# A change to a kernel

A Trainium2 kernel in raw Bass. Each change is traced through the code before it is run; then its result is given, and at the end why.

## The inputs

From the reference program:

~~~python
kernel_name = 'mk_early_fusion_d2_tok_img768_r4_1d703c'
~~~

The reference program's inputs, by name, type and shape:

~~~text
x: float32 [32, 3, 128, 128]
txt: float32 [32, 32, 192]
L0_tok_weight: float32 [192, 3, 16, 16]
L0_tok_move_bias: float32 [3]
L0_attn_Wq: float32 [192, 192]
L0_attn_bq: float32 [192]
L0_attn_Wk: float32 [192, 192]
L0_attn_bk: float32 [192]
L0_attn_Wv: float32 [192, 192]
L0_attn_bv: float32 [192]
L0_attn_Wo: float32 [192, 192]
L0_attn_bo: float32 [192]
L0_ffn_slots: float32 [64, 192]
L0_ffn_scale: float32 [64]
L0_ffn_fc1_weight: float32 [64, 192, 768]
L0_ffn_fc1_bias: float32 [64, 768]
L0_ffn_fc2_weight: float32 [64, 768, 192]
L0_ffn_fc2_bias: float32 [64, 192]
L0_ffn_norm_weight: float32 [192]
L1_attn_Wq: float32 [192, 192]
L1_attn_Wk: float32 [192, 192]
L1_attn_Wv: float32 [192, 192]
L1_ffn_Wr: float32 [192, 8]
L1_ffn_W1: float32 [8, 192, 768]
L1_ffn_b1: float32 [8, 768]
L1_ffn_W2: float32 [8, 768, 192]
L1_ffn_b2: float32 [8, 192]
~~~

## The kernel

This version passes the check below. Parts that the changes do not touch are left out, as marked.

~~~python
from contextlib import ExitStack
import itertools
import math
import numpy as np
import concourse.bass as bass
from concourse import mybir
F32 = mybir.dt.float32
BF16 = mybir.dt.bfloat16
F32R = mybir.dt.float32r
ALU = mybir.AluOpType
ACT = mybir.ActivationFunctionType
AX = mybir.AxisListType
# ... lines 13 to 57 left out
def item(eng, sem, b, per=1):
    eng.wait_ge(sem, b * per + per)
def reused(eng, sem, b, depth, per=1):
    if not isinstance(b, int) or b >= depth:
        eng.wait_ge(sem, b * per - (depth - 1) * per)
# ... lines 63 to 95 left out
def build(nc, A):
    with ExitStack() as ctx:
        g = Prog(nc)
        def sem(name):
            return ctx.enter_context(nc.semaphore(name))
        def sb(name, shape, dt=F32):
            return ctx.enter_context(nc.sbuf_tensor(name, shape, dt))
        g.ident = sb("ident", [128, 128])
# ... lines 104 to 106 left out
        g.s_const = sem("s_const")
# ... lines 108 to 114 left out
        g.s_a1 = sem("s_a1")
# ... lines 116 to 121 left out
        g.s_e, g.s_hi, g.s_lo, g.s_top, g.s_b1r = (sem(n) for n in ("s_e", "s_hi", "s_lo", "s_top", "s_b1r"))
        g.s_x = [sem(f"s_x{i}") for i in range(NX)]
        g.s_add = sem("s_add")
        g.s_ring = [sem(f"s_ring{i}") for i in range(NU)]
# ... lines 126 to 160 left out
    at = 0
# ... lines 162 to 240 left out
def attention0(nc, A, g):
# ... lines 242 to 251 left out
    with ExitStack() as ctx:
        def sem(name):
            return g.phase_sem("a_" + name)
        def sb(name, shape, dt=F32):
            return ctx.enter_context(nc.sbuf_tensor("a_" + name, shape, dt))
# ... lines 257 to 285 left out
        assert sum(sizes) <= (NU - 1) * UNIT
# ... lines 287 to 292 left out
        s_we, s_ones, s_wsign, s_wabs, s_sfps, s_sf = (
            sem(n) for n in ("we", "ones", "wsign", "wabs", "sfps", "sf"))
        s_x = [sem(f"x{c}") for c in range(NCH)]
        s_txt = [sem(f"txt{c}") for c in range(NCH)]
        s_sign, s_row, s_edge, s_tile, s_out, s_est, s_lnv, s_lnl, s_lnr, s_nmr = (
            sem(n) for n in ("sign", "row", "edge", "tile", "out", "est", "lnv", "lnl", "lnr", "nmr"))
        s_w, s_slw = g.s_w0, g.s_slw
        s_set, s_vset = sem("set"), sem("vset")
        s_xn, s_bo, s_xTp, s_xTs, s_qp, s_kp, s_vp, s_qs, s_ks, s_vs = (
            sem(n) for n in ("xn", "bo", "xTp", "xTs", "qp", "kp", "vp", "qs", "ks", "vs"))
        s_sc, s_mx, s_sub, s_exp, s_sum = (sem(n) for n in ("sc", "mx", "sub", "exp", "sum"))
        s_pTp, s_pTs, s_oTp, s_oTs, s_op, s_res, s_st, s_mv = (
            sem(n) for n in ("pTp", "pTs", "oTp", "oTs", "op", "res", "st", "mv"))
        s_sl, s_slT, s_mid, s_spread, s_ln = (sem(n) for n in ("sl", "slT", "mid", "spread", "ln"))
        (s_u, s_sq, s_scales, s_raw, s_lg, s_lgT, s_cmx, s_csub, s_cexp, s_csum, s_crs, s_c,
         s_dmx, s_dsub, s_dexp, s_dsum, s_drs, s_d, s_dTp, s_dTs, s_cTp, s_cTs, s_yp, s_ys) = (
             sem(n) for n in ("u", "sq", "scales", "raw", "lg", "lgT", "cmx", "csub", "cexp", "csum", "crs", "c",
# ... lines 310 to 350 left out
        def _(sp):
# ... lines 352 to 354 left out
            for c in range(NCH):
# ... lines 356 to 358 left out
                if c == 0:
                    sp.dma_start(g.ident[:, :], A["ident"]).then_inc(g.s_const, 16)
# ... lines 361 to 369 left out
        def _(pool):
# ... lines 371 to 386 left out
            def norm_input(b):
                pool.wait_ge(s_nmr, b // SPC + 1)
                if b >= 2:
                    pool.wait_ge(s_xTp, b - 1)
# ... lines 391 to 395 left out
            def centre(b):
                pool.wait_ge(s_mv, b + 1)
                if b >= NU_ROWS:
                    pool.wait_ge(s_yp, (b - NU_ROWS) // CH + 1)
                    pool.wait_ge(s_xTp, b - NU_ROWS + LAG + 1)
# ... lines 401 to 430 left out
        def _(act):
# ... lines 432 to 459 left out
            def x_copy(t):
                first, past = (0 if t < B else 2), (4 if t >= LAG else 2)
                act.wait_ge(s_xTp, t + 1)
# ... lines 463 to 512 left out
            def y_copy(q):
                act.wait_ge(s_yp, q + 1)
                act.activation(g.yT[:, :, :, chunk(q)].rearrange("p k s b -> p b k s"), b_y(q), ACT.Copy).then_inc(s_ys, 1)
# ... lines 516 to 544 left out
        def _(v):
# ... lines 546 to 563 left out
            def divide(b):
# ... lines 565 to 567 left out
                v.transpose(turned[:, :, :, :].rearrange("p r n lane -> p (r n lane)"),
                            bank_oT.rearrange("p r t -> p (r t)")).then_inc(s_sum, 1)
                v.wait_ge(s_sum, 3 * b + 1)
                v.reciprocal(recip[:, :, :], turned[:, :, :, DH]).then_inc(s_sum, 1)
                v.wait_ge(s_sum, 3 * b + 2)
                v.tensor_tensor(packed[:, :, 0:NG, :], turned[:, :, :, 0:DH].rearrange("p r n d -> p n r d"),
                                recip[:, :, :].rearrange("p r n -> p n r").unsqueeze(3).broadcast_to([128, TB, NG, DH]),
                                ALU.mult).then_inc(s_sum, 1)
                v.wait_ge(s_sum, 3 * b + 3)
# ... lines 577 to 692 left out
        def _(pe):
# ... lines 694 to 712 left out
            for k in range(2):
                mm = pe.transpose(slT_ps[:, k, :], sl[:, k * HALF:(k + 1) * HALF], g.ident[0:NS, 0:NS])
# ... lines 715 to 718 left out
            def transposes(t):
# ... lines 720 to 727 left out
                for k in range(2):
                    if t < B:
                        mm = pe.transpose(bank_x[:, k, :], xn[:, t % 2, k * HALF:(k + 1) * HALF], g.ident[0:T, 0:T])
                for k in range(2):
                    if t >= LAG:
                        mm = pe.transpose(bank_x[:, 2 + k, :], u[:, (t - LAG) % NU_ROWS, k * HALF:(k + 1) * HALF],
                                          g.ident[0:T, 0:T])
                mm.then_inc(s_xTp, 1)
# ... lines 736 to 766 left out
            def turn(r):
                def stage(b):
# ... lines 769 to 774 left out
                    for j in range(HG):
                        mm = pe.transpose(bank_pT(b, r)[:, j * T:(j + 1) * T], p[:, b % 2, r * HG + j, :], g.ident[0:T, 0:T])
# ... lines 777 to 819 left out
            def transpose_logits(q):
                pe.wait_ge(s_lg, q + 1)
                for n in range(CH):
                    mm = pe.transpose(b_lgT(q)[:, n, :], lg[:, q % 2, n, :], g.ident[0:T, 0:T])
                mm.then_inc(s_lgT, 1)
            def turn_dispatch(q):
# ... lines 826 to 828 left out
                else:
                    pe.wait_ge(s_dsub, q + 1)
                    if q >= 1:
                        pe.wait_ge(s_ys, q)
                for n in range(CH):
                    mm = pe.transpose(b_dT(q)[:, n, :], dm[:, n, :], g.ident[0:NS, 0:NS])
                mm.then_inc(s_dTp, 1)
            def turn_combine(q):
# ... lines 837 to 841 left out
                for n in range(CH):
                    for r in range(2):
                        mm = pe.matmul(b_cT(q)[64 * r:64 * r + 64, n, :], lg[:, q % 2, n, :], g.ident[0:T, 0:T],
# ... lines 845 to 893 left out
        def sb(name, shape, dt=F32):
            return ctx.enter_context(nc.sbuf_tensor("m_" + name, shape, dt))
# ... lines 896 to 898 left out
def slot_ffn(nc, A, g):
    with ExitStack() as ctx:
        def sem(name):
            return g.phase_sem("f_" + name)
        def sb(name, shape, dt=F32):
            return ctx.enter_context(nc.sbuf_tensor("f_" + name, shape, dt))
# ... lines 905 to 909 left out
        s_y2T = sem("y2T")
        s_b1, s_b2, s_h1, s_hid_a, s_hid_v, s_hTp, s_hb, s_gelu, s_y2p, s_y2s = (
            sem(n) for n in ("b1", "b2", "h1", "hid_a", "hid_v", "hTp", "hb", "gelu", "y2p", "y2s"))
# ... lines 913 to 917 left out
        def _(sp):
            sp.dma_start(b1[:, :, :, :], A["slot_b1"].rearrange("p (g k c) -> p g k c", g=NGR, k=NCK)).then_inc(s_b1, 16)
            for quad in range(4):
                sp.dma_start(g.y2[32 * quad:32 * quad + 32, :, :], A["fc2_b"][quad].unsqueeze(0).broadcast_to(
                    [B, HALF, SH])).then_inc(s_b2, 16)
            for u in range(NU, NGR * PER):
                gr, part = ORDER[u - NU]
                if part < 2:
                    sp.wait_ge(s_h1, 2 * gr + 2)
# ... lines 927 to 931 left out
        def _(act):
            def evacuate(gr):
                for n in range(2):
                    act.wait_ge(s_h1, 2 * gr + n + 1)
                    if gr >= 1:
                        act.wait_ge(s_hTp, 3 * gr)
# ... lines 938 to 949 left out
        def _(v):
            def evacuate(gr):
                for n in range(2):
                    v.wait_ge(s_h1, 2 * gr + n + 1)
                    if gr >= 1:
                        v.wait_ge(s_hTp, 3 * gr)
                    v.tensor_copy(hid[:, 1, n * N2:(n + 1) * N2], b_h[n][1]).then_inc(s_hid_v, 1)
            def add_bias(gr):
                for q in range(3):
                    v.wait_ge(s_hTp, 3 * gr + q + 1)
# ... lines 960 to 965 left out
            def y_copy(gr):
                v.wait_ge(s_y2p, 2 * gr + 2)
                if gr == 0:
                    v.wait_ge(s_b2, 4 * 16)
# ... lines 970 to 981 left out
        def _(pe):
# ... lines 983 to 986 left out
            def first(gr):
# ... lines 988 to 991 left out
                for n in range(2):
# ... lines 993 to 999 left out
                    mm.then_inc(s_h1, 1)
            def turn(gr):
                pe.wait_ge(s_hid_a, 2 * gr + 2)
                pe.wait_ge(s_hid_v, 2 * gr + 2)
                for q in range(3):
                    if gr >= 1:
                        pe.wait_ge(s_hb, 3 * (gr - 1) + q + 1)
                    for m in range(4):
                        r, k = (4 * q + m) // FC, (4 * q + m) % FC
                        mm = pe.transpose(b_hT[q][:, 128 * m:128 * (m + 1)], hid[:, r, 128 * k:128 * (k + 1)], g.ident[:, :])
                    mm.then_inc(s_hTp, 1)
# ... lines 1011 to 1031 left out
def attention1(nc, A, g):
    with ExitStack() as ctx:
        def sem(name):
            return g.phase_sem("b_" + name)
        def sb(name, shape, dt=F32):
            return ctx.enter_context(nc.sbuf_tensor("b_" + name, shape, dt))
# ... lines 1038 to 1050 left out
        s_keep, s_hTp, s_hTs, s_gp, s_gs, s_ones = (
            sem(n) for n in ("keep", "hTp", "hTs", "gp", "gs", "ones"))
        (s_xTp, s_xTs, s_qk, s_v, s_vs, s_ra, s_rot, s_rTp, s_rTs, s_sc, s_msk, s_mx, s_nm, s_exp, s_rs,
         s_pTp, s_pTs, s_o, s_res, s_st, s_ln) = (sem(n) for n in (
             "xTp", "xTs", "qk", "v", "vs", "ra", "rot", "rTp", "rTs", "sc", "msk", "mx", "nm", "exp", "rs",
# ... lines 1056 to 1070 left out
        s_cmm, s_cres, s_cst, s_lnv, s_lnl, s_lnr, s_meanp, s_means, s_wc = (
            sem(n) for n in ("cmm", "cres", "cst", "lnv", "lnl", "lnr", "meanp", "means", "wc"))
# ... lines 1073 to 1084 left out
        def _(v):
# ... lines 1086 to 1126 left out
            def residual(b, i):
                item(v, s_rs, b)
                item(v, s_o, b)
                reused(v, s_hTp, b, 4)
# ... lines 1131 to 1173 left out
        def _(act):
            def x_copy(b, i):
                item(act, s_xTp, b)
# ... lines 1177 to 1195 left out
            def h_copy(b, i):
                item(act, s_hTp, b)
# ... lines 1198 to 1230 left out
        def _(pe):
# ... lines 1232 to 1249 left out
            def transpose_x(b, i):
                item(pe, s_cres, b)
                reused(pe, s_xTs, b, 1)
                for k in range(2):
                    mm = pe.transpose(b_x[:, k, :], g.h[:, b, k * HALF:(k + 1) * HALF], g.ident[0:T, 0:T])
                mm.then_inc(s_xTp, 1)
            def transpose_qk(b, i):
                item(pe, s_rot, b)
                reused(pe, s_rTs, b, 1)
                for m in range(4):
                    mm = pe.transpose(b_rT[:, m, :], ra[:, i % 2, m * HALF:(m + 1) * HALF], g.ident[0:T, 0:T])
                mm.then_inc(s_rTp, 1)
            def transpose_p(b, i):
                item(pe, s_exp, b)
                reused(pe, s_pTs, b, 1)
                pe.transpose(b_pT, p[:, i % 2, :], g.ident[0:T, 0:T]).then_inc(s_pTp, 1)
# ... lines 1266 to 1287 left out
            def turn_h(b, i):
# ... lines 1289 to 1291 left out
                for k in range(2):
                    mm = pe.transpose(b_hT[:, k, :], hn[:, i, k * HALF:(k + 1) * HALF], g.ident[0:T, 0:T])
                mm.then_inc(s_hTp, 1)
# ... lines 1295 to 1304 left out
def route(nc, A, g):
    with ExitStack() as ctx:
        def sem(name):
            return g.phase_sem("r1_" + name)
        def sb(name, shape, dt=F32):
            return ctx.enter_context(nc.sbuf_tensor("r1_" + name, shape, dt))
        iota, padrow, before, tokid = g.iota, g.padrow, g.before, g.tokid
# ... lines 1312 to 1315 left out
        key, oh, both, cnt, cum, zero, tef, lst = carve(g.late, (
            [T, B, NE], [T, 2, B, NE], [T, B, NE], [T, NE, B], [T, NE, B], [128, DX], [T, NTILES], [128, 2, NTILES]))
# ... lines 1318 to 1328 left out
        s_b1, s_b1h, s_b1l = sem("b1"), sem("b1h"), sem("b1l")
# ... lines 1330 to 1334 left out
        s_h, s_zero, s_norm, s_tab = (sem(n) for n in ("h", "zero", "norm", "tab"))
        s_ones, s_v, s_d, s_ex, s_both, s_pre, s_occ, s_info, s_ohp, s_part, s_chi, s_clo, s_list = (
            sem(n) for n in ("ones", "v", "d", "ex", "both", "pre", "occ", "info", "ohp", "part", "chi", "clo", "list"))
# ... lines 1338 to 1358 left out
        def _(pool):
# ... lines 1360 to 1365 left out
            pool.wait_ge(g.s_top, sum(p[0] for p in g.pieces))
# ... lines 1367 to 1413 left out
                link(v.scalar_tensor_tensor(key[:, :, :], key[:, :, :], -float(NE), experts, ALU.mult, ALU.add))
                link(v.tensor_reduce(place[:, 0, :], key[:, :, :], AX.X, ALU.min))
                link(v.tensor_tensor(oh[:, k, :, :], key[:, :, :], wide(place[:, 0, :], NE), ALU.is_equal))
                if k == 0:
                    link(v.scalar_tensor_tensor(lg2[:, :, :], oh[:, 0, :, :], -1e30, g.lg[:, :, :], ALU.mult, ALU.add))
            v.tensor_tensor(ex[:, :], m[:, 1, :], m[:, 0, :], ALU.subtract).then_inc(s_d, 1)
            v.tensor_tensor(both[:, :, :], oh[:, 0, :, :], oh[:, 1, :, :], ALU.add).then_inc(s_both, 1)
            v.wait_ge(s_ex, 1)
            link(v.tensor_scalar(c[:, 1, :], ex[:, :], 1.0, None, ALU.add))
            link(v.reciprocal(c[:, 0, :], c[:, 1, :]))
            link(v.tensor_tensor(c[:, 1, :], ex[:, :], c[:, 0, :], ALU.mult))
            v.wait_ge(s_pre, 1)
            link(v.tensor_copy(cnt[:, :, :], b_cnt))
            link(v.tensor_tensor_scan(cum[:, :, :].rearrange("p e b -> p (e b)"), ones[:, :],
                                      cnt[:, :, :].rearrange("p e b -> p (e b)"), 0.0, ALU.mult, ALU.add))
            upto_, n_, tiles, ctiles, shift = (e8[:, i, :] for i in range(5))
            start = e8[:, 5, :]
            link(v.tensor_copy(upto_, cum[:, :, B - 1]))
            link(v.memset(start, 0.0))
            link(v.tensor_copy(e8[:, 5, 1:NE], e8[:, 0, 0:NE - 1]))
            link(v.tensor_tensor(n_, upto_, start, ALU.subtract))
            link(v.tensor_scalar(tiles, n_, 1.0 / 128, 127.0 / 128 - 0.5 + 1.0 / 256, ALU.mult, ALU.add))
            link(v.tensor_scalar(tiles, tiles, MAGIC, None, ALU.add))
            link(v.tensor_scalar(tiles, tiles, -MAGIC, None, ALU.add))
            link(v.tensor_tensor_scan(ctiles, ones[:, 0:NE], tiles, 0.0, ALU.mult, ALU.add))
            link(v.tensor_tensor(shift, ctiles, tiles, ALU.subtract))
            link(v.scalar_tensor_tensor(shift, shift, 128.0, start, ALU.mult, ALU.subtract))
            link(v.tensor_tensor(pos[:, :, :], cum[:, :, :], cnt[:, :, :], ALU.subtract))
            link(v.tensor_tensor(pos[:, :, :], b_intra, pos[:, :, :], ALU.add))
            link(v.tensor_tensor(pos[:, :, :], pos[:, :, :], wide(shift, B), ALU.add))
            for k in range(2):
                link(v.tensor_tensor(key[:, :, :], pos[:, :, :].rearrange("p e b -> p b e"), oh[:, k, :, :], ALU.mult))
                link(v.tensor_reduce(place[:, k, :], key[:, :, :], AX.X, ALU.add))
            link(v.tensor_scalar(tile[:, :, :], place[:, :, :], 1.0 / 128, -0.5 + 1.0 / 256, ALU.mult, ALU.add))
            link(v.tensor_scalar(tile[:, :, :], tile[:, :, :], MAGIC, None, ALU.add))
            link(v.tensor_scalar(tile[:, :, :], tile[:, :, :], -MAGIC, None, ALU.add))
            link(v.scalar_tensor_tensor(row[:, :, :], tile[:, :, :], -128.0, place[:, :, :], ALU.mult, ALU.add))
            flat = lambda x: x[:, :, :].rearrange("p k b -> p (k b)")
            v.tensor_copy(c_hi[:, :, :], c[:, :, :]).then_inc(s_chi, 1)
            v.wait_ge(s_chi, 1)
            v.tensor_tensor(c_lo[:, :, :], c[:, :, :], c_hi[:, :, :].bitcast(F32), ALU.subtract).then_inc(s_clo, 1)
            for q in range(NP):
                cols = slice(PART * q, PART * q + PART)
                if q >= 2:
                    v.wait_ge(s_part, q - 1)
                v.tensor_tensor(info[:, q % 2, :, 0, :], iota[0:T, 0:NTILES].unsqueeze(1).broadcast_to([T, PART, NTILES]),
                                wide(flat(tile)[:, cols], NTILES), ALU.is_equal).then_inc(s_occ, 1)
                v.tensor_tensor(ohp[:, q % 2, :, :], iota[0:T, :].unsqueeze(1).broadcast_to([T, PART, 128]),
                                wide(flat(row)[:, cols], 128), ALU.is_equal).then_inc(s_ohp, 1)
                v.wait_ge(s_occ, q + 1)
                v.tensor_tensor(info[:, q % 2, :, 2, :], info[:, q % 2, :, 0, :].bitcast(F32),
                                wide(flat(c_hi)[:, cols].bitcast(F32), NTILES), ALU.mult).then_inc(s_ohp, 1)
            link(v.tensor_tensor(tge[:, :, :], wide(iota[0:T, 0:NTILES], NE),
                                 ctiles.unsqueeze(1).broadcast_to([T, NTILES, NE]), ALU.is_ge))
            link(v.tensor_reduce(tef[:, :], tge[:, :, :], AX.X, ALU.add))
            link(v.tensor_scalar(g.te[0:T, :], tef[:, :], float(NE - 1), None, ALU.min))
            v.wait_ge(s_list, 1)
            link(v.tensor_copy(lst[:, 0, :], b_list[:, 0, :]))
            link(v.scalar_tensor_tensor(lst[:, 1, :], lst[:, 0, :], padrow[:, 1:2], b_list[:, 1, :], ALU.mult, ALU.add))
            link(v.tensor_scalar(g.idx[:, :], lst[:, 1, :], padrow[:, 0:1], None, ALU.add))
            link(v.tensor_copy(g.cw[:, :], b_list[:, 2, :]))
            link(v.tensor_tensor(g.cw[:, :], b_list[:, 3, :], g.cw[:, :], ALU.add))
        @block.tensor
        def _(pe):
            pe.wait_ge(s_both, 1)
            flat = both[:, :, :].rearrange("p b e -> p e b")
            pe.matmul(b_intra, before[:, :], flat, start=True, stop=True)
            pe.matmul(b_cnt, ones[:, 0:T], flat, start=True, stop=True).then_inc(s_pre, 1)
            for q in range(NP):
                pe.wait_ge(s_ohp, 2 * q + 2)
                pe.wait_ge(s_info, 2 * q + 2)
                for j in range(PART):
                    mm = pe.matmul(b_list, ohp[:, q % 2, j, :], info[:, q % 2, j, :, :], start=(q == 0 and j == 0),
                                   stop=(q == NP - 1 and j == PART - 1))
                mm.then_inc(s_list if q == NP - 1 else s_part, 1)
def expert_tiles(nc, A, g):
    with ExitStack() as ctx:
        def sem(name):
            return g.phase_sem("x_" + name)
        def sb(name, shape, dt=F32):
            return ctx.enter_context(nc.sbuf_tensor("x_" + name, shape, dt))
        N2 = F // 2
        xg = sb("xg", [128, NX, DX])
        one = sb("one", [128, 128])
        x_hi = sb("x_hi", [128, 2, 128], F32R)
        x_lo = sb("x_lo", [128, 2, 128], F32R)
        hid = sb("hid", [128, F])
        h_hi = sb("h_hi", [128, FC, 128], F32R)
        h_lo = sb("h_lo", [128, FC, 128], F32R)
        b2 = sb("b2", [128, NE, D])
        ys = sb("ys", [128, 2, D])
        (s_b2, s_mem, s_one, s_lo_v, s_sum, s_xTp, s_xh, s_xl, s_h1, s_r0, s_r1, s_hTp, s_hh, s_hl, s_y, s_ya, s_ys) = (
            sem(n) for n in ("b2", "mem", "one", "lo_v", "sum", "xTp", "xh", "xl", "h1", "r0", "r1", "hTp", "hh", "hl", "y", "ya",
                             "ys"))
        s_x, s_add = g.s_x, g.s_add
        b_x = g.ps[:, 0, 0:256].rearrange("p (k t) -> p k t", k=2)
        b_h = [g.ps[:, 1 + n, 0:N2] for n in range(2)]
        b_hT = [g.ps[:, 3 + n, 0:3 * 128].rearrange("p (k t) -> p k t", k=3) for n in range(2)]
        b_y = [g.ps[:, 5 + i, 0:2 * D].rearrange("p (two d) -> p two d", two=2) for i in range(2)]
        n_early = len(g.pieces)
        on_pool = [n for n in range(len(g.late_pieces)) if n % 2 == 1]
        on_vector = [n for n in range(len(g.late_pieces)) if n % 2 == 0]
        block = ctx.enter_context(nc.Block())
        @block.sync
        def _(sp):
# ... lines 1519 to 1528 stand in the diff
                        pool.wait_ge(s_xTp, t - NX + 1)
# ... lines 1530 to 1535 stand in the diff
                        _, full, hi, lo = g.late_pieces[n]
                        pool.tensor_tensor(lo, full, hi.bitcast(F32), ALU.subtract).then_inc(g.s_lo, 1)
                i = t - 4
                if i >= 0:
                    pool.wait_ge(s_ys, i + 1)
                    if i >= 1:
                        pool.wait_ge(s_add, 16 * i)
                    pool.indirect_dma_start(out=A["out"][:, :],
                                            out_offset=bass.IndirectOffsetOnAxis(ap=g.idx[:, i:i + 1], axis=0),
                                            in_=ys[:, i % 2, :], in_offset=None, compute_op=ALU.add).then_inc(s_add, 16)
            pool.wait_ge(s_add, 16 * NTILES)
        @block.scalar
        def _(act):
            def x_copy(i, u):
                item(act, s_xTp, i)
                reused(act, s_h1, i, 1, 2)
                act.activation(x_hi[:, :, :], b_x, ACT.Copy).then_inc(s_xh, 1)
            def relu(i, u):
                reused(act, s_hTp, i, 1, 2)
                act.wait_ge(s_h1, i * 2 + 1)
                act.activation(hid[:, 0:N2], b_h[0], ACT.Relu).then_inc(s_r0, 1)
            def turn_copy(i, u):
                reused(act, s_y, i, 1)
                for n in range(2):
                    act.wait_ge(s_hTp, i * 2 + n + 1)
                    act.activation(h_hi[:, 3 * n:3 * n + 3, :], b_hT[n], ACT.Copy).then_inc(s_hh, 1)
            def weigh(i, u):
                item(act, s_ya, i)
                act.activation(ys[:, u % 2, :], ys[:, u % 2, :], ACT.Copy,
                               scale=g.cw[:, bass.ds(i, 1)]).then_inc(s_ys, 1)
            steps(act, NTILES, [(relu, 1), (x_copy, 0), (turn_copy, 1), (weigh, 2)])
        @block.vector
        def _(v):
            for n in on_vector:
                v.wait_ge(g.s_hi, n_early + n + 1)
                _, full, hi, lo = g.late_pieces[n]
                v.tensor_tensor(lo, full, hi.bitcast(F32), ALU.subtract).then_inc(s_lo_v, 1)
            v.wait_ge(s_b2, 16)
            def x_rest(i, u):
                item(v, s_xh, i)
                v.tensor_tensor(x_lo[:, 0, :], b_x[:, 0, :], x_hi[:, 0, :].bitcast(F32), ALU.subtract)
                v.tensor_tensor(x_lo[0:64, 1, :], b_x[0:64, 1, :], x_hi[0:64, 1, :].bitcast(F32),
                                ALU.subtract).then_inc(s_xl, 1)
            def relu(i, u):
                reused(v, s_hTp, i, 1, 2)
                v.wait_ge(s_h1, i * 2 + 2)
                v.tensor_scalar(hid[:, N2:F], b_h[1], 0.0, None, ALU.max).then_inc(s_r1, 1)
            def turn_rest(i, u):
                for n in range(2):
                    v.wait_ge(s_hh, i * 2 + n + 1)
                    v.tensor_tensor(h_lo[:, 3 * n:3 * n + 3, :], b_hT[n], h_hi[:, 3 * n:3 * n + 3, :].bitcast(F32),
                                    ALU.subtract).then_inc(s_hl, 1)
            def add_bias(i, u):
                e = v.value_load(g.te[0:1, bass.ds(i, 1)], min_val=0, max_val=NE - 1)
                item(v, s_y, i)
                if not isinstance(i, int) or i >= 2:
                    v.wait_ge(s_add, i * 16 - 16)
                v.tensor_tensor(ys[:, u % 2, :].unsqueeze(1), b_y[u % 2][:, 0, :].unsqueeze(1), b2[:, bass.ds(e, 1), :],
                                ALU.add).then_inc(s_sum, 1)
                item(v, s_sum, i)
                v.tensor_tensor(ys[:, u % 2, :], b_y[u % 2][:, 1, :], ys[:, u % 2, :], ALU.add).then_inc(s_ya, 1)
# ... lines 1597 to 1603 stand in the diff
            def pick(i, u):
                pe.reg_load(regs[u], g.te[0:1, bass.ds(i, 1)])
            def expert(u):
                return pe.snap(regs[u], min_val=0, max_val=NE - 1)
            def weights(w, rows, e, cols):
                return w[0:rows, bass.ds(e, 1), cols].rearrange("p a f -> p (a f)")
            def transpose_x(i, u):
                if isinstance(i, int):
                    pe.wait_ge(s_x[u], 16 * (i // NX + 1))
                else:
                    pe.wait_ge(s_x[u], (i - u) * (16 // NX) + 16)
                reused(pe, s_xl, i, 1)
                for k in range(2):
                    mm = pe.transpose(b_x[:, k, :], xg[:, u, k * 128:(k + 1) * 128], g.ident[:, :])
                mm.then_inc(s_xTp, 1)
# ... lines 1619 to 1624 stand in the diff
                    for m, (x, k, w, rows) in enumerate(terms):
                        mm = pe.matmul(b_h[n], x[0:rows, k, :], weights(w, rows, e, slice(n * N2, (n + 1) * N2)),
                                       start=(m == 0), stop=(m == len(terms) - 1))
                    mm.then_inc(s_h1, 1)
            def turn(i, u):
                item(pe, s_r0, i)
                item(pe, s_r1, i)
                reused(pe, s_hl, i, 1, 2)
                for n in range(2):
                    for k in range(3):
                        c = 3 * n + k
                        mm = pe.transpose(b_hT[n][:, k, :], hid[:, c * 128:(c + 1) * 128], g.ident[:, :])
                    mm.then_inc(s_hTp, 1)
            def second(i, u):
                if isinstance(i, int) and i == 0:
                    pe.wait_ge(g.s_lo, n_early + len(on_pool))
                    pe.wait_ge(s_lo_v, len(on_vector))
                e = expert(u)
                reused(pe, s_ya, i, 2)
                for k in range(FC):
                    pe.wait_ge(s_hl, i * 2 + k // 3 + 1)
                    pe.matmul(b_y[u % 2], h_hi[:, k, :], g.w_pairs[:, :, k, bass.ds(e, 1), :].rearrange("p two a d -> p two (a d)"),
                              start=(k == 0), stop=False)
                    mm = pe.matmul(b_y[u % 2][:, 1, :], h_lo[:, k, :], g.w_pairs[:, 1, k, bass.ds(e, 1), :].rearrange(
                        "p a d -> p (a d)"), start=False, stop=(k == FC - 1))
                mm.then_inc(s_y, 1)
            steps(pe, NTILES, [(pick, 0), (transpose_x, 0), (second, 2), (turn, 1), (first, 0)])
def lay_out(i):
    a = {k: np.asarray(v) for k, v in i.items()}
    x = a["x"]
    xs = np.zeros_like(x)
    xs[:, :, 1:, 1:] = x[:, :, :-1, :-1]
    n = 128 // PATCH
    xs = xs.reshape(B, CIN, n, PATCH, n, PATCH).transpose(3, 5, 1, 0, 2, 4).reshape(KC, 128, B * n * n)
    w = a["L0_tok_weight"].transpose(2, 3, 1, 0).reshape(KP, D)
    kw = (np.arange(KP) // CIN) % PATCH
    q = {
        "x_patches": xs,
        "txt": a["txt"],
        "tok_w": w,
        "tok_move": np.tile(a["L0_tok_move_bias"], KP // CIN).reshape(KC, 128).T,
        "tok_keep": (kw != 0).astype(np.float32).reshape(KC, 128).T,
        "ident": np.eye(128, dtype=np.float32),
        "head_mask": np.kron(np.ones((HH // 2, 1)), np.kron(np.eye(2), np.ones((DH, 1)))).astype(np.float32),
        "a0_wqk": np.concatenate([np.concatenate([a["L0_attn_Wq"], a["L0_attn_Wk"]], 1),
                                  np.concatenate([a["L0_attn_bq"], a["L0_attn_bk"]])[None]], 0),
        "a0_wv": np.concatenate([a["L0_attn_Wv"], a["L0_attn_bv"][None]], 0),
        "a0_bo": a["L0_attn_bo"],
    }
    rows = slot_rows()
    q.update({"norm_w": a["L0_ffn_norm_weight"], "slots": a["L0_ffn_slots"][rows], "slot_scale": a["L0_ffn_scale"][rows],
              "fc2_b": a["L0_ffn_fc2_bias"][rows].reshape(2, SH, 2, HALF).transpose(2, 0, 3, 1).reshape(4, HALF, SH)})
    w1 = a["L0_ffn_fc1_weight"].reshape(2, NGR, 2, 2, KQ, 64, F)
    q["slot_w1"] = w1.transpose(1, 2, 0, 5, 3, 4, 6).reshape(2 * NGR, 128, UNIT)
    w2 = a["L0_ffn_fc2_weight"].reshape(2, NGR, SC, FC, 128, D)
    q["slot_w2"] = w2.transpose(1, 0, 4, 2, 3, 5).reshape(2 * NGR, 128, UNIT)
    q["slot_b1"] = a["L0_ffn_fc1_bias"].reshape(2, NGR, SC, FC, 128).transpose(4, 1, 0, 3, 2).reshape(128, NS * FC)
    theta = np.float32(10000.0) ** (-2.0 * np.arange(D // 2, dtype=np.float32) / np.float32(D))
    angle = np.arange(T, dtype=np.float32)[:, None] * theta[None, :].astype(np.float32)
    cos, sin = np.cos(angle).astype(np.float32), np.sin(angle).astype(np.float32)
    q["rope_cos"] = np.tile(np.repeat(cos, 2, axis=1), (1, 2))
    q["rope_sin"] = np.tile(sin, (1, 2))
    q["rope_nsin"] = -q["rope_sin"]
    q["causal"] = np.where(np.tril(np.ones((T, T), bool)), 0.0, -1e30).astype(np.float32)
    q["a1_wqkv"] = np.concatenate([a["L1_attn_Wq"], a["L1_attn_Wk"], a["L1_attn_Wv"]], 1)
    q.update({"moe_wr": a["L1_ffn_Wr"], "moe_b1": a["L1_ffn_b1"], "moe_b2": a["L1_ffn_b2"]})
    w1, w2 = a["L1_ffn_W1"].transpose(1, 0, 2).reshape(D, NW1), a["L1_ffn_W2"]
    q["moe_w"] = np.concatenate([w1[:128], np.concatenate([w1[128:], w1[128:]], 0),
                                 w2.reshape(NE, FC, 128, D).transpose(2, 1, 0, 3).reshape(128, NW2)], 1)
    q["iota"] = np.tile(np.arange(128, dtype=np.float32), (128, 1))
    pad = NTOK + np.arange(128, dtype=np.float32)
    q["padrow"] = np.stack([pad, -pad], 1)
    q["before"] = np.triu(np.ones((T, T), np.float32), 1)
    q["tokid"] = (np.arange(T)[:, None] + T * np.arange(B)[None, :]).astype(np.float32)
    wo = np.zeros((2, HG, 2, DH, D), np.float32)
    heads = a["L0_attn_Wo"].reshape(NH, DH, D)
    for r in range(NG):
        for s in range(HG):
            wo[r // 2, s, r % 2] = heads[head_at(r, s)]
    q["a0_wo"] = wo.reshape(2 * 128, D)
# ... lines 1705 to 1719 left out
~~~

## The check

Each version is built for the chip and then run in the instruction-level simulator with its race detector on. The run must end, and the outputs must be finite and agree with the reference within bounds. A version can fail by a data race, a semaphore race, a deadlock, NaN or inf, wrong values, a read of memory that it has not written, or a refusal by the build. The simulator fills memory that was never written with NaN and refuses most reads of bytes that still belong to an earlier tile.

## Change 1, to the kernel above

~~~diff
--- before.py
+++ after.py
@@ -1519,10 +1519,6 @@
             sp.dma_start(b2[:, :, :], A["moe_b2"].unsqueeze(0).broadcast_to([128, NE, D])).then_inc(s_b2, 16)
         @block.gpsimd
         def _(pool):
-            pool.memset(one[:, :], 1.0).then_inc(s_mem, 1)
-            pool.wait_ge(s_mem, 1)
-            pool.tensor_copy(x_lo[64:128, 1, :], one[64:128, :]).then_inc(s_one, 1)
-            pool.wait_ge(s_one, 1)
             for t in range(NTILES + 4):
                 if t < NTILES:
                     if t >= NX:
@@ -1530,6 +1526,10 @@
                     pool.indirect_dma_start(out=xg[:, t % NX, :], out_offset=None, in_=A["xtab"][:, :],
                                             in_offset=bass.IndirectOffsetOnAxis(ap=g.idx[:, t:t + 1], axis=0)
                                             ).then_inc(s_x[t % NX], 16)
+                if t == 0:
+                    pool.memset(one[:, :], 1.0).then_inc(s_mem, 1)
+                    pool.wait_ge(s_mem, 1)
+                    pool.tensor_copy(x_lo[64:128, 1, :], one[64:128, :]).then_inc(s_one, 1)
                 if t == NX - 1:
                     for n in on_pool:
                         pool.wait_ge(g.s_hi, n_early + n + 1)
@@ -1597,7 +1597,6 @@
             steps(v, NTILES, [(relu, 1), (x_rest, 0), (turn_rest, 1), (add_bias, 2)])
         @block.tensor
         def _(pe):
-            pe.wait_ge(s_one, 1)
             pe.wait_ge(g.s_lo, n_early)
             pe.wait_ge(g.s_b1r, 32)
             regs = [pe.alloc_register(f"tile_expert{u}") for u in range(UNROLL)]
@@ -1619,6 +1618,8 @@
             def first(i, u):
                 e = expert(u)
                 item(pe, s_xl, i)
+                if isinstance(i, int) and i == 0:
+                    pe.wait_ge(s_one, 1)
                 terms = ((x_hi, 0, g.w_lo["a"], 128), (x_hi, 0, g.w_hi["a"], 128), (x_lo, 0, g.w_hi["a"], 128),
                          (x_hi, 1, g.w_lo["b"], 128), (x_lo, 1, g.w_hi["b"], 66))
                 for n in range(2):
~~~

### Trace

1. Hunks in order.
 - Pool start: four lines go, namely the memset of `one` (s_mem), `pool.wait_ge(s_mem, 1)`, the copy into `x_lo[64:128, 1, :]` (s_one), and `pool.wait_ge(s_one, 1)`.
 - Pool loop: three of them return under `if t == 0:`, after the first gather. The Pool wait on s_one does not return.
 - PE start: `pe.wait_ge(s_one, 1)` goes.
 - PE `first`: the same wait appears after `item(pe, s_xl, i)`, for integer `i == 0` only.
 - Shapes, banks and allocations are unchanged.

2. Pool, trip t = 0. The gather into `xg[:, 0, :]` is issued with s_x[0] += 16. Then `one` is set, s_mem becomes 1, Pool waits for 1, copies `one[64:128, :]`, and s_one becomes 1. The read of `one` after its write is covered by the retained wait `pool.wait_ge(s_mem, 1)`. That matters because the Trainium skill's GPSIMD page says consecutive Pool instructions are not a barrier between cores. The neighbouring gather touches `xg`, `g.idx` and `A["xtab"]`, none of which is `one` or `x_lo`.

3. Does the dropped Pool wait on s_one protect a later Pool instruction? At t = 1 Pool gathers into `xg[:, 1, :]`. At t = NX-1 it reads `full` and `hi` and writes `lo` of late pieces. From t = 4 it reads `ys` and `g.idx`. No printed Pool line reads or writes `x_lo` or `one` again, so that wait ordered nothing within Pool that is now exposed.

4. Who reads the moved bytes? In `first`, the term `(x_lo, 1, g.w_hi["b"], 66)` reads `x[0:66, 1, :]`, so partitions 64 and 65 come from the Pool copy. The term `(x_lo, 0, ..., 128)` reads plane 0, all written by Vector. `transpose_x` reads `xg` and `g.ident`; `turn` reads `hid`; `second` reads `h_hi` and `h_lo`. Only `first` needs s_one, and the new wait stands above its matmul loop.

5. Is `i` a Python integer on the first trip? The body of `steps` is left out (lines 63 to 95). The passing `second`, at lag 2, carries its late-weight waits under `isinstance(i, int) and i == 0`, with no other wait on s_lo_v printed. The PE list `[(pick, 0), (transpose_x, 0), (second, 2), (turn, 1), (first, 0)]` puts `second` for item 0 at step 2. If step 2 is unrolled with an integer, step 0, which comes before it, would be unrolled too, giving `first` i = 0. This is an inference from printed lines, since the helper itself is hidden.

6. Middle and last trips. For i = 1, or a symbolic i, `first` has no s_one wait. PE passed the wait at i = 0, and s_one only rises to 1 once. Rows 64 to 127 of plane 1 are never rewritten: Vector writes `x_lo[:, 0, :]` and `x_lo[0:64, 1, :]`. The latter stops at partition 63, disjoint from the Pool write. The ones therefore persist to the last tile, and the Vector and Pool writes need no mutual order.

7. Could the new position deadlock? PE for item 0 waits s_x[0] >= 16, s_xl >= 1, then s_one >= 1. Pool reaches s_one at t = 0 after waiting only on its own s_mem; its first waits on PE are `pool.wait_ge(s_xTp, t - NX + 1)` at t = NX. ACT needs s_xTp, which PE posts in `transpose_x`, now before the s_one wait. Vector needs s_xh from ACT. No cycle closes.

8. Did either removed wait give order to another access? PE still waits `g.s_lo >= n_early` and `g.s_b1r >= 32` at its start. `transpose_x` now may start before Pool's copy, but it reads `xg` behind `pe.wait_ge(s_x[u], 16 * (i // NX + 1))`, with u = 0, and writes bank 0. For the gather itself, the deleted front lines waited only on Pool's own semaphores, so they proved nothing about `g.idx` or `xtab`. Issuing it earlier loses no ordering edge.

9. Legality and semaphores: the memset and the copy keep their operands, SBUF only, the copy's starting at partition 64, with `x_lo` still F32R. s_mem and s_one each get one increment, and each wait can be met only by that one.

10. Weighing: no fault was followed to a failure. The riskiest access is the PE read of `x_lo[64:66, 1, :]` in the first tile, closed by `pe.wait_ge(s_one, 1)` in `first`. What remains open is the unseen `steps`, supported by the same guard in `second`. The forecast is a pass.

Verdict before the run: it passes the check (chance of passing: 94 in 100).

### Result

The version failed with a data race.

~~~text
RaceCondition: Serialization hazard (Pool instruction with Q7 core 4 reading SBUF partitions 64-79 then Pool instruction with Q7 core 0 reading SBUF partitions 64-79): the earlier instruction completes at semaphore $107 >= 16 and engine Pool has only waited for $107 >= 0 when the current instruction issues; two Q7 cores both reading, or both writing, the same 16 SBUF partitions at the same time can corrupt data and hang the Pool engine (seen on trn2 hardware). Make the Pool engine wait for the earlier instruction's completion before it issues the current one.
Earlier instruction:
I-10144 :  PL DMACopy out=[dt.float32@x_xg_set:[[1024, 128], [1, 256]]] in=[dt.float32@xtab_set:[[256, 3200], [1, 256]], dt.uint32@idx_set:[[55, 128], [1, 1]], R[Pool_last_index_10142]] queue=qPoolDynamic mode=Copy oob_is_err=True cce_op=AluOpType.bypass single_packet=False ant_dge_precooked=False  update:S[s_x0]+=16
Current instruction:
I-10147 :  PL TensorCopy wait:S[x_mem]>=1 out=[dt.float32r@x_x_lo_set+16512:[[256, 64], [1, 128]]] in=[dt.float32@x_one_set+8192:[[128, 64], [1, 128]]]  update:S[x_one]++1
~~~

## Trying a fix

The message pairs two Pool instructions. I-10144, the gather for t = 0, has core 4 reading `g.idx` on partitions 64-79 and completes at $107 (`s_x[0]`) >= 16. I-10147, the copy of `one[64:128, :]`, counts cores from its start partition, so core 0 reads 64-79. Pool has waited only for $107 >= 0: `pool.wait_ge(s_mem, 1)` covers the memset, not the gather. Moving the copy below the gather set this off. Dropping `pool.wait_ge(s_one, 1)` opens the mirror pair, the copy's core 0 against core 4 of the gather at t = 1. Kept between gather 0 and gather 1, this copy needs both completions: `s_x[0]` before the copy and `s_one` after it. Moving the copy back to the front would undo the earlier gather; waits around the copy keep it.

~~~diff
--- before.py
+++ after.py
@@ -1530,5 +1530,7 @@
                     pool.memset(one[:, :], 1.0).then_inc(s_mem, 1)
                     pool.wait_ge(s_mem, 1)
+                    pool.wait_ge(s_x[0], 16)
                     pool.tensor_copy(x_lo[64:128, 1, :], one[64:128, :]).then_inc(s_one, 1)
+                    pool.wait_ge(s_one, 1)
                 if t == NX - 1:
                     for n in on_pool:
~~~

Gather 0 is complete before the shifted copy starts, and the copy is complete before gather 1 is issued, so both pairs are closed. The waits add no cycle: Pool issued gather 0 itself, and the copy waits on no other engine. The next increment of `s_x[0]` follows at t = NX, after the wait on Pool. The remaining risk is the hidden `steps` and whether its first item is an integer; it is small. Chance of passing: 93 in 100.

The patched version passed the check.

The run confirms that the reported pair is gone and that no other fault showed. The patch cures it; the patched version was not run on a chip. The wait on `s_one` before gather 1 follows from the slices, but no run tested it alone. Given up are the overlap of gather 0 with the copy and with gather 1, which is now issued only after gather 0 has completed, and the removal of the Pool wait on `s_one`; the early gather and PE's later wait stay. Memset and copy could instead stand before gather 0, with the waits on `s_mem` and `s_one`, but that takes back the early gather.

## Why change 1 failed

The rule that decides the case comes from the message: two Q7 cores must not both read, or both write, the same 16 partitions at once, even where the tensors differ. Before the change the copy came first, and `pool.wait_ge(s_one, 1)` held Pool until it completed, before any gather.

A run on a chip could go wrong: the message says such a pair can corrupt data and hang the Pool engine, as seen on trn2 hardware. This kernel on a chip: not run.

The trace in hindsight. Step 2 says "The neighbouring gather touches `xg`, `g.idx` and `A["xtab"]`, none of which is `one` or `x_lo`". That is true of the bytes, but it does not clear the pair. The step assumed that only shared bytes make a hazard, and applied the skill's warning on consecutive Pool instructions only to the memset and copy.

Step 3 is false too: the dropped `pool.wait_ge(s_one, 1)` also held the copy away from the following gather. At t = 1 the slices expose the next gather to the copy in the same way; the message does not name that pair, and the patched version closes it as well. Step 8's "loses no ordering edge" is wrong, since the old waits ordered the copy before the first gather. Step 9 saw "starting at partition 64" and weighed it only for legality. Step 10 is wrong to call the PE read of `x_lo[64:66, 1, :]` the riskiest access and to leave only `steps` open: the fault lay between two Pool instructions, so its forecast of a pass was false. The reading of PE's waits in step 4 and the absence of a cycle in step 7 stand.

To carry over. When a Pool compute instruction is moved across another Pool instruction, such as a gather, or a wait between the two is dropped, map each operand's Q7 cores from its start partition. Where different cores both read, or both write, the same 16 partitions, look for a Pool wait on the earlier instruction's completion, even if the tensors differ.
